# A change to a kernel

A Trainium2 kernel in raw Bass. Each change is traced through the code before it is run; then its result is given, and at the end why.

## The inputs

From the reference program:

~~~python
kernel_name = 'mk_adj_resnorm_d1_adj_r2_4f5836'
_drawn_inputs = setup_inputs
def setup_inputs(seed: int=0):
    np.random.seed(seed)
    _w = jnp.asarray
    def _rec_inputs():
        import jax
        import jax.numpy as jnp
        _gk = jax.random.key(seed)
        x = -0.0005207 + 1.001 * jax.random.normal(jax.random.fold_in(_gk, 1), (4096, 128), jnp.float32)
        _a = jax.random.bernoulli(jax.random.fold_in(_gk, 2), 0.000976562, (4096, 4096))
        _a = jnp.logical_or(_a, jnp.swapaxes(_a, -1, -2))
        _a = jnp.logical_or(_a, jnp.eye(4096, dtype=bool))
        adj = _a.astype(jnp.int32)
        return (x, adj)
    x, adj = _rec_inputs()
    def _L0_gnn_setup():
        import math
        import jax, jax.numpy as jnp
        import numpy as np
        N = 4096
        F_IN = 128
        F_OUT = 128
        key = jax.random.key(seed)
        ks = jax.random.split(key, 9)
        s = 1.0 / math.sqrt(F_IN)
        return {'x': jax.random.normal(ks[0], (N, F_IN), dtype=jnp.float32), 'adj': jax.random.randint(ks[1], (N, N), 0, 2, dtype=jnp.int32), 'Wq': jax.random.uniform(ks[2], (F_OUT, F_IN), jnp.float32, -s, s), 'bq': jax.random.uniform(ks[3], (F_OUT,), jnp.float32, -s, s), 'Wk': jax.random.uniform(ks[4], (F_OUT, F_IN), jnp.float32, -s, s), 'bk': jax.random.uniform(ks[5], (F_OUT,), jnp.float32, -s, s), 'Wv': jax.random.uniform(ks[6], (F_OUT, F_IN), jnp.float32, -s, s), 'bv': jax.random.uniform(ks[7], (F_OUT,), jnp.float32, -s, s)}
    _L0_gnn_all = _L0_gnn_setup()
    _L0_gnn_in = {k: v for k, v in _L0_gnn_all.items() if k in ('Wq', 'bq', 'Wk', 'bk', 'Wv', 'bv')}
    del _L0_gnn_all
    return {'x': x, 'adj': adj, 'L0_gnn_Wq': _L0_gnn_in['Wq'], 'L0_gnn_bq': _L0_gnn_in['bq'], 'L0_gnn_Wk': _L0_gnn_in['Wk'], 'L0_gnn_bk': _L0_gnn_in['bk'], 'L0_gnn_Wv': _L0_gnn_in['Wv'], 'L0_gnn_bv': _L0_gnn_in['bv']}
def setup_inputs(seed=0):
    import zlib
    import numpy as np
    out = dict(_drawn_inputs(seed))
    spreads = {}
    factors = {'L0_gnn_bq': 8.0, 'L0_gnn_bk': 8.0}
    for name, (base, spread) in spreads.items():
        noise = np.random.default_rng([zlib.crc32(name.encode()), seed]).standard_normal(out[name].shape)
        drawn = base * np.exp(spread * noise) if base else spread * noise
        out[name] = jnp.asarray(drawn.astype(out[name].dtype))
    for name, factor in factors.items():
        out[name] = (out[name] * factor).astype(out[name].dtype)
    return out
~~~

## The kernel

This version passes the check below. Parts that the changes do not touch are left out, as marked.

~~~python
import math
from contextlib import ExitStack
import concourse.bass as bass
from concourse import mybir
ALU = mybir.AluOpType
ACT = mybir.ActivationFunctionType
AX_X = mybir.AxisListType.X
F32 = mybir.dt.float32
F16 = mybir.dt.float16
I32 = mybir.dt.int32
P = 128
STEPS = 8
BANK = 512
PIECE = 2 * BANK
MASKED = -9000000000000000.0
EPS = 1e-5
LOG_P_SCALE = 15.0 * math.log(2.0)
DMA_COLS = (PIECE, PIECE)
BY_DMA = len(DMA_COLS)
FIRST_PE = sum(DMA_COLS) // BANK
PE_GROUPS = STEPS - FIRST_PE
T_AT = {4: 6, 5: 7, 6: 8, 7: 10}
PV_ORDER = (4, 5, 6, 0, 1, 7, 2, 3)
Q_AT = (8, 9, 10, 11, 12, 13, 14)
Q_BANK = (None, 1, 0, 1, 0, 2, 3, 2)
ROW_MOST = 2.0 ** 20
V_FIRST = 2
V_AT = {2: 3, 3: 4, 4: 5, 5: 6, 6: 7, 7: 8}
X_COPIES = (0, 1, 2, 4, 3, 5, 6, 7)
X_FIRST = 6
POOL_OPS = 11
LOW_PARTS = 4
LAST_OPS = 9
WARM_UP = 12
X_CHUNKS = ((0, 1), (1, 2), (2, 3), (3, 4), (4, 6), (6, 8))
HAS_ATT, HAS_Y, HAS_MEAN = 2, 5, 6
def attention_kernel(nc, x, adj, wq, bq, wk, bk, wv, bv, out):
    N, D = x.shape
    TILES = N // P
    PIECES = N // PIECE
    BLOCKS = BANK // P
    SCALE = float(D) ** -0.5
    VW = 2 * D
    assert D == P and N == STEPS * BANK and TILES % 2 == 0
    with ExitStack() as ctx:
        def sb(name, shape, dt):
            return ctx.enter_context(nc.sbuf_tensor(name, shape, dt))
        def psum(name, shape):
            return ctx.enter_context(nc.psum_tensor(name, shape, F32))
        def sem(name):
            return ctx.enter_context(nc.semaphore(name))
        ps_scores = [psum(f"ps_scores{n}", [P, PIECE]) for n in range(2)]
        ps_t = [psum(f"ps_t{n}", [P, BANK]) for n in range(2)]
        ps_out = [psum(f"ps_out{n}", [P, BANK]) for n in range(2)]
        x_rows = sb("x_rows", [P, TILES, D], F32)
        x_t = sb("x_t", [P, N], F32)
        w_rows = sb("w_rows", [P, 3, D], F32)
        w_qk = sb("w_qk", [P, D], F32)
        wv_t = sb("wv_t", [P, D], F32)
        bq_k = sb("bq_k", [P, 1], F32)
        bk_wide = sb("bk_wide", [P, P], F32)
        row_w = sb("row_w", [P, D], F32)
        row_b = sb("row_b", [P, 1], F32)
        row_raw = sb("row_raw", [P, TILES], F32)
        row_least = sb("row_least", [P, TILES], F32)
        row_neg = sb("row_neg", [P, TILES], F32)
        row_log = sb("row_log", [P, TILES], F32)
        row_const = sb("row_const", [P, 1], F32)
        row_prod = sb("row_prod", [P, 2, BLOCKS, D], F32)
        b_cols = sb("b_cols", [P, 2], F32)
        bv_rows = sb("bv_rows", [P, D], F32)
        ident = sb("ident", [P, P], F32)
        q_hi = sb("q_hi", [P, N], F16)
        q_lo = sb("q_lo", [P, N], F16)
        k_hi = sb("k_hi", [P, N], F16)
        k_lo = sb("k_lo", [P, N], F16)
        v_parts = sb("v_parts", [P, TILES, VW], F16)
        v_sb = sb("v_sb", [P, 2, BLOCKS, D], F32)
        adj_sb = [sb(f"adj{n}", [P, N], I32) for n in range(2)]
        mask_sb = [a[:, :].bitcast(F32) for a in adj_sb]
        s_sb = [sb(f"scores{n}", [P, N], F32) for n in range(2)]
# ... lines 82 to 112 left out
        w_in = sem("w_in")
        wv_in = sem("wv_in")
        b_in = sem("b_in")
        bv_in = sem("bv_in")
        x_in = [sem(f"x_in{n}") for n in range(len(X_CHUNKS))]
        consts_set = sem("consts_set")
        ident_set = sem("ident_set")
        wide_set = sem("wide_set")
        fold_ready = sem("fold_ready")
        fold_copied = sem("fold_copied")
        row_ready = sem("row_ready")
        row_copied = sem("row_copied")
        row_multiplied = sem("row_multiplied")
        row_summed = sem("row_summed")
        row_set = sem("row_set")
        wvt_ready = sem("wvt_ready")
        wvt_copied = sem("wvt_copied")
        xt_ready = sem("xt_ready")
        xt_copied = sem("xt_copied")
        k_hi_made = sem("k_hi_made")
        k_lo_made = sem("k_lo_made")
        proj_ready = sem("proj_ready")
        proj_hi = sem("proj_hi")
        proj_lo = sem("proj_lo")
        v_ready = sem("v_ready")
        v_copied = sem("v_copied")
        v_lo = sem("v_lo")
# ... lines 140 to 177 left out
        def ps_xt(g):
            return ps_four[g if g < 4 else g % 2][:, :]
        ps_fold = ps_scores[1]
        FOLD, FOLD_B, WV, ROW, ROW_B = (slice(a, b) for a, b in ((0, D), (D, D + 1), (BANK, BANK + D), (2 * D, 3 * D),
                                                              (3 * D, 3 * D + 1)))
        def ps_q(g):
            return ps_scores[0][:, BANK:PIECE] if g == 0 else ps_four[Q_BANK[g]][:, :]
        def wait_x_copied(engine, g):
            engine.wait_ge(xt_copied, X_COPIES.index(g) + 1)
        def wait_x_free(engine, g):
            wait_x_copied(engine, g)
            engine.wait_ge(k_lo_made, g + 1)
        def wait_x_in(engine, g):
            for n, (begin, end) in enumerate(X_CHUNKS):
                if begin <= g < end:
                    engine.wait_ge(x_in[n], 16)
        def q_at(t):
            return [1 + Q_AT.index(t)] if t in Q_AT else []
        def v_at(t):
            return [g for g in V_AT if V_AT[g] == t]
        def ps_v(g):
            return ps_out[g % 2]
        def pv_count(i, g):
            return STEPS * i + PV_ORDER.index(g) + 1
        def exp_count(i, c):
            return PIECES * i + c + 1
        def bank_of(s, g):
            return (PE_GROUPS * s + g - FIRST_PE) % 2
        LAST = TILES - 1
        LAST_PE = DMA_COLS[0] // BANK
# ... lines 208 to 220 left out
        def _(sp):
# ... lines 222 to 240 left out
            def period(p, n, head=True, turns_0=True, turns_1=True, stores=True, loads=True):
                if turns_1:
                    turn(p - 2, n, 1)
                if head:
                    load_half(p + 1, 1 - n, 1, False)
                if stores:
                    store(p - 4, n)
                if turns_0:
                    turn(p - 1, 1 - n, 0)
                if loads:
                    load_half(p + 2, n, 0, False)
# ... lines 252 to 268 left out
            sp.wait_ge(last_done, LAST_OPS)
            sp.dma_start(out_tiled[TILES - 1], y_out[:, 1, :]).then_inc(stored[1], 16)
            for n in range(2):
                sp.wait_ge(stored[n], 16 * (TILES // 2))
        @block.gpsimd
        def _(pool):
            nc.gpsimd.memset(ident[:, :], 0.0).then_inc(consts_set, 1)
            for n, value in enumerate((-1.0 / D, 1.0 / D, EPS, -0.5, -1.0)):
                nc.gpsimd.memset(stat_consts[:, n:n + 1], value).then_inc(consts_set, 1)
            nc.gpsimd.memset(row_const[:, 0:1], LOG_P_SCALE).then_inc(consts_set, 1)
            pool.wait_ge(consts_set, 7)
            nc.gpsimd.affine_select(out=ident[:, :], in_=ident[:, :], compare_op=ALU.not_equal, fill=1.0,
                                    base=0, pattern=[[-1, P]], channel_multiplier=1).then_inc(ident_set, 1)
            def row_terms(g):
                pool.wait_ge(row_copied, 2)
                wait_x_in(pool, g)
                if g >= 2:
                    pool.wait_ge(row_summed, 3 * g - 5)
                for b in range(BLOCKS):
                    last = nc.gpsimd.tensor_tensor(row_prod[:, g % 2, b, :], x_rows[:, g * BLOCKS + b, :], row_w[:, :], ALU.mult)
                last.then_inc(row_multiplied, 1)
            def row_logs(g):
                rows = slice(g * BLOCKS, (g + 1) * BLOCKS)
                pool.wait_ge(row_summed, 3 * g + 3)
                nc.gpsimd.tensor_tensor(row_log[:, rows], row_const[:, 0:1].to_broadcast([P, BLOCKS]), row_neg[:, rows],
                                        ALU.subtract).then_inc(row_set, 1)
            row_terms(0)
            row_terms(1)
            for g in range(STEPS):
                pool.wait_ge(v_copied, 2 * g + 2)
                for h in range(2):
                    part = slice(g * BLOCKS + 2 * h, g * BLOCKS + 2 * h + 2)
                    last = nc.gpsimd.tensor_tensor(v_parts[:, part, 0:D], v_sb[:, g % 2, 2 * h:2 * h + 2],
                                                   v_parts[:, part, D:2 * D], ALU.subtract)
                last.then_inc(v_lo, 1)
                if g == 1:
                    row_logs(0)
            def low_rows(i, s, c):
                pool.wait_ge(rows_hi, BY_DMA * i + c + 1)
                w = DMA_COLS[c]
                for b in range(LOW_PARTS):
                    cols = slice(b * w // LOW_PARTS, (b + 1) * w // LOW_PARTS)
                    last = nc.gpsimd.tensor_tensor(p_rows[c][:, w:][:, cols], s_sb[s][:, c * PIECE:c * PIECE + w][:, cols],
                                                   p_rows[c][:, 0:w][:, cols], ALU.subtract)
                last.then_inc(rows_lo, 1)
            def finish_att(i, s, done, base):
                pool.wait_ge(att_ready, i + 1)
                nc.gpsimd.tensor_tensor(att_sum[:, s, :], att2[:, s, 0:D], att2[:, s, D:2 * D], ALU.add).then_inc(done, 1)
                pool.wait_ge(done, base + 1)
                nc.gpsimd.tensor_tensor(att[:, s, :], att_sum[:, s, :], bv_rows[:, :], ALU.add).then_inc(done, 1)
            def finish_y(i, s, done, base):
# ... lines 320 to 333 left out
            def finish_norm(i, s, done, base, first):
                one = slice(s, s + 1)
                pool.wait_ge(sqsum_ready, i + 1)
                nc.gpsimd.tensor_tensor(var[:, one], sq_sum[:, one], stat_consts[:, 1:2], ALU.mult).then_inc(done, 1)
                pool.wait_ge(done, base + 8)
                nc.gpsimd.tensor_tensor(var_eps[:, one], var[:, one], stat_consts[:, 2:3], ALU.add).then_inc(done, 1)
                pool.wait_ge(done, base + 9)
                nc.gpsimd.tensor_tensor(rstd[:, one], var_eps[:, one], stat_consts[:, 3:4], ALU.pow).then_inc(done, 1)
                pool.wait_ge(done, base + 10)
                if not first:
                    pool.wait_ge(stored[s], 8 * (i - s))
                nc.gpsimd.tensor_tensor(y_out[:, s, :], centred[:, s, :], rstd[:, one].to_broadcast([P, D]),
                                        ALU.mult).then_inc(done, 1)
            def period(p, n, has_rows=True, has_end=True, first=False):
                base = POOL_OPS * (p - 3)
                if has_end:
                    finish_att(p - 3, 1 - n, pool_done, base)
                if has_rows:
                    low_rows(p - 1, 1 - n, 0)
                if has_end:
                    finish_y(p - 3, 1 - n, pool_done, base)
                    finish_mean(p - 3, 1 - n, pool_done, base)
                if has_rows:
                    low_rows(p - 1, 1 - n, 1)
                if has_end:
                    finish_norm(p - 3, 1 - n, pool_done, base, first)
            period(1, 1, has_end=False)
            period(2, 0, has_end=False)
            row_terms(2)
            pool.wait_ge(bv_in, 16)
            for p in range(3, 10):
                period(p, p % 2, first=p < 5)
                row_logs(p - 2)
                if p < 8:
                    row_terms(p)
            with pool.Fori(5, TILES // 2) as pair:
                for n in range(2):
                    period(2 * pair + n, n)
            finish_att(LAST - 2, 1, late_done[1], 0)
# ... lines 373 to 379 left out
            finish_norm(LAST - 1, 0, late_done[0], 0, False)
            pool.wait_ge(last_done, 8)
            nc.gpsimd.tensor_tensor(rstd[:, 1:2], var_eps[:, 1:2], stat_consts[:, 3:4], ALU.pow).then_inc(last_rstd, 1)
        @block.scalar
        def _(act):
            act.dma_start(w_rows[:, 0, :], wq).then_inc(w_in, 16)
            act.dma_start(w_rows[:, 1, :], wk).then_inc(w_in, 16)
            act.dma_start(b_cols[:, 0:1], bq.rearrange("(p a) -> p a", a=1)).then_inc(b_in, 16)
            act.dma_start(b_cols[:, 1:2], bk.rearrange("(p a) -> p a", a=1)).then_inc(b_in, 16)
            act.dma_start(w_rows[:, 2, :], wv).then_inc(wv_in, 16)
            def copy_x(g):
                act.wait_ge(xt_ready, g + 1)
                nc.scalar.activation(x_t[:, g * BANK:(g + 1) * BANK], ps_xt(g), ACT.Copy).then_inc(xt_copied, 1)
            def late_copy_x(g):
                act.wait_ge(k_lo_made, g + 1)
                nc.scalar.activation(x_t[:, g * BANK:(g + 1) * BANK], ps_xt(g), ACT.Copy).then_inc(xt_copied, 1)
            def high_of_k(g):
                act.wait_ge(xt_ready, g + 1)
                nc.scalar.activation(k_hi[:, g * BANK:(g + 1) * BANK], ps_xt(g), ACT.Copy).then_inc(k_hi_made, 1)
            def high_of_q(g):
                act.wait_ge(proj_ready, g + 1)
                act.wait_ge(fold_copied, 2)
                nc.scalar.activation(q_hi[:, g * BANK:(g + 1) * BANK], ps_q(g), ACT.Identity, bias=bq_k[:, 0:1]).then_inc(proj_hi, 1)
            def copy_v(g):
                act.wait_ge(v_ready, g + 1)
                if g >= 2:
                    act.wait_ge(v_lo, g - 1)
                v = ps_v(g)[:, :].rearrange("p (b d) -> p b d", d=D)
                nc.scalar.activation(v_sb[:, g % 2], v, ACT.Copy).then_inc(v_copied, 1)
                nc.scalar.activation(v_parts[:, g * BLOCKS:(g + 1) * BLOCKS, D:2 * D], v, ACT.Copy).then_inc(v_copied, 1)
            copy_x(0)
            high_of_k(0)
            high_of_k(1)
            high_of_q(0)
            high_of_k(2)
            high_of_k(3)
            late_copy_x(1)
            act.wait_ge(wvt_ready, 1)
            nc.scalar.activation(wv_t[:, :], ps_fold[:, WV], ACT.Copy).then_inc(wvt_copied, 1)
            late_copy_x(2)
            for g in range(4, STEPS):
                if g == 5:
# ... lines 422 to 425 left out
                high_of_k(g)
            def exp_piece(i, s, c, first):
                if c == 0:
                    act.wait_ge(max_ready, i + 1)
                    if not first:
                        act.wait_ge(recip_ready, i - 1)
                cols = slice(c * PIECE, (c + 1) * PIECE)
                nc.scalar.activation(s_sb[s][:, cols], s_sb[s][:, cols], ACT.Exp,
# ... lines 434 to 467 left out
            def period(p, n, has_1=True, has_2=True, has_3=True, warm=True):
                for j in range(STEPS):
                    if not warm and j % 2 == 1 and has_1:
                        exp_piece(p - 1, 1 - n, j // 2, True)
                    if not warm:
                        for g in v_at(STEPS * p + j):
                            copy_v(g)
                        for m in q_at(STEPS * p + j):
                            high_of_q(m)
                    for g in range(FIRST_PE, STEPS):
                        if T_AT[g] + 1 == j + STEPS and has_2:
                            high_part(p - 2, n, g, not warm and p == 2)
                        if T_AT[g] + 1 == j and has_1:
                            high_part(p - 1, 1 - n, g, not warm and p == 1)
                    if j == 2 and has_1:
                        high_rows(p - 1, 1 - n, 0, not warm and p == 1)
                    if j == 6 and has_1:
                        high_rows(p - 1, 1 - n, 1, not warm and p == 1)
                    if warm and j % 2 == 1 and has_1:
                        exp_piece(p - 1, 1 - n, j // 2, False)
                    if j == 1 and has_3:
                        attention(p - 3, 1 - n)
                    if j == 3 and has_3:
                        elu_exp(p - 3, 1 - n, pool_done, POOL_OPS * (p - 3))
                    if j == 5 and has_3:
                        row_sum(p - 3, 1 - n, pool_done, POOL_OPS * (p - 3))
                    if j == 7 and has_3:
                        square_sum(p - 3, 1 - n, pool_done, POOL_OPS * (p - 3))
# ... lines 496 to 519 left out
            square_sum(LAST - 1, 0, late_done[0], 0)
            act.wait_ge(last_done, 3)
            nc.scalar.activation(exp_neg[:, 1, :], neg[:, 1, :], ACT.Exp).then_inc(last_exp, 1)
        @block.vector
        def _(dve):
            def low_of_q(g):
                cols = slice(g * BANK, (g + 1) * BANK)
                dve.wait_ge(proj_hi, g + 1)
                nc.vector.scalar_tensor_tensor(out=q_lo[:, cols], in0=ps_q(g), scalar=bq_k[:, 0:1],
                                               in1=q_hi[:, cols], op0=ALU.add, op1=ALU.subtract).then_inc(proj_lo, 1)
            def row_sums(g):
                rows = slice(g * BLOCKS, (g + 1) * BLOCKS)
                dve.wait_ge(row_multiplied, g + 1)
                nc.vector.tensor_reduce(row_raw[:, rows], row_prod[:, g % 2], AX_X, ALU.add).then_inc(row_summed, 1)
                dve.wait_ge(row_summed, 3 * g + 1)
                nc.vector.tensor_scalar(row_least[:, rows], row_raw[:, rows], row_b[:, 0:1], ROW_MOST, ALU.add,
                                        ALU.min).then_inc(row_summed, 1)
                dve.wait_ge(row_summed, 3 * g + 2)
                nc.vector.tensor_scalar(row_neg[:, rows], row_least[:, rows], -ROW_MOST, -1.0, ALU.max,
                                        ALU.mult).then_inc(row_summed, 1)
            def low_of_k(g):
                cols = slice(g * BANK, (g + 1) * BANK)
                dve.wait_ge(k_hi_made, g + 1)
                nc.vector.tensor_tensor(k_lo[:, cols], ps_xt(g), k_hi[:, cols], ALU.subtract).then_inc(k_lo_made, 1)
            def mask_piece(i, s, c):
                cols = slice(c * PIECE, (c + 1) * PIECE)
                dve.wait_ge(adj_in[s][c // 2], 8 * (i - s) + 16)
                nc.vector.tensor_scalar(mask_sb[s][:, cols], adj_sb[s][:, cols], 0.0, MASKED / SCALE,
                                        ALU.is_le, ALU.mult).then_inc(mask_ready, 1)
            def masked_piece(i, s, c, first):
                cols = slice(c * PIECE, (c + 1) * PIECE)
                if not first:
# ... lines 552 to 561 left out
            def row_max(i, s):
                dve.wait_ge(masked_ready, PIECES * (i + 1))
                nc.vector.tensor_reduce(max_raw[:, s:s + 1], max_parts[:, s, :], AX_X, ALU.max,
                                        negate=True).then_inc(max_found, 1)
                dve.wait_ge(max_found, i + 1)
                dve.wait_ge(row_set, i // BLOCKS + 1 if isinstance(i, int) else STEPS)
                nc.vector.scalar_tensor_tensor(out=neg_max[:, s:s + 1], in0=row_neg[:, bass.ds(i, 1)], scalar=max_raw[:, s:s + 1],
                                               in1=row_log[:, bass.ds(i, 1)], op0=ALU.add, op1=ALU.add).then_inc(max_ready, 1)
            def low_part(i, s, g):
                k = g - FIRST_PE
                dve.wait_ge(phi_ready, PE_GROUPS * i + k + 1)
                nc.vector.tensor_tensor(p_lo[:, k, :], ps_t[bank_of(s, g)][:, :], p_hi[:, k, :],
                                        ALU.subtract).then_inc(plo_ready, 1)
            def reciprocal(i, s):
                dve.wait_ge(exp_done, PIECES * (i + 1))
                nc.vector.tensor_reduce(p_sum[:, s:s + 1], p_sums[:, s, :], AX_X, ALU.add).then_inc(psum_found, 1)
                dve.wait_ge(psum_found, i + 1)
                nc.vector.reciprocal(recip[:, s:s + 1], p_sum[:, s:s + 1]).then_inc(recip_ready, 1)
            def late_high_part(g):
                k = g - FIRST_PE
# ... lines 582 to 623 left out
            def period(p, n, has_scores=True, has_1=True, has_2=True, warm=True, makes_mask=True, rows_at={}):
                for j in range(STEPS):
                    for g in range(FIRST_PE, STEPS):
                        if T_AT[g] + 1 == j + STEPS and has_2:
                            low_part(p - 2, n, g)
                        if T_AT[g] + 1 == j and has_1:
                            low_part(p - 1, 1 - n, g)
                    if j % 2 == 1 and has_scores:
                        masked_piece(p, n, j // 2, not warm and p < 2)
                    if j == 7 and has_scores:
                        row_max(p, n)
                    if j == 1 and has_2:
                        reciprocal(p - 2, n)
                    if has_scores and not warm and p == 0 and j in (1, 3):
                        low_of_k(X_FIRST + j // 2)
                    if has_scores and not warm and p == 0:
                        for c in ((1,), (2, 3), (), ())[j // 2] if j % 2 == 1 else ():
                            mask_piece(0, 0, c)
                        for c in ((), (), (0,), (1, 2))[j // 2] if j % 2 == 1 else ():
                            mask_piece(1, 1, c)
                    elif has_scores:
                        if j == 1:
                            mask_piece(p, n, 3)
                        if j in (3, 5, 7) and makes_mask:
                            mask_piece(p + 1, 1 - n, j // 2 - 1)
                    if j in rows_at:
                        row_sums(rows_at[j])
                    if not warm:
                        for m in q_at(STEPS * p + j):
                            low_of_q(m)
            dve.wait_ge(fold_ready, 1)
            nc.vector.tensor_copy(w_qk[:, :], ps_fold[:, FOLD]).then_inc(fold_copied, 1)
            dve.wait_ge(fold_ready, 2)
            nc.vector.tensor_copy(bq_k[:, 0:1], ps_fold[:, FOLD_B]).then_inc(fold_copied, 1)
            low_of_k(0)
            dve.wait_ge(b_in, 16 * 2)
            nc.vector.tensor_copy(bk_wide[:, :], b_cols[:, 1:2].to_broadcast([P, P])).then_inc(wide_set, 1)
            low_of_k(1)
            low_of_q(0)
            low_of_k(2)
            dve.wait_ge(row_ready, 1)
            nc.vector.tensor_scalar(row_w[:, :], ps_fold[:, ROW], SCALE, None, ALU.mult).then_inc(row_copied, 1)
            nc.vector.tensor_scalar(row_b[:, 0:1], ps_fold[:, ROW_B], SCALE, None, ALU.mult).then_inc(row_copied, 1)
            for g in range(3, X_FIRST):
                low_of_k(g)
            row_sums(0)
            mask_piece(0, 0, 0)
            period(0, 0, has_1=False, has_2=False, warm=False)
            period(1, 1, has_2=False, warm=False)
            for p in range(2, 10):
                period(p, p % 2, rows_at={4: p - 1} if p <= STEPS else {})
            with dve.Fori(5, TILES // 2 - 1) as pair:
                for n in range(2):
                    period(2 * pair + n, n)
            period(TILES - 2, 0)
# ... lines 679 to 692 left out
        def _(pe):
            def project_q(g):
                users = [m for m in range(1, g) if Q_BANK[m] == Q_BANK[g]]
                if g == 0:
                    pe.wait_ge(fold_copied, 1)
                elif users:
                    pe.wait_ge(proj_lo, users[-1] + 1)
                elif Q_BANK[g] < 2:
                    wait_x_free(pe, 6 + Q_BANK[g])
                else:
                    pe.wait_ge(v_copied, 2 * (6 + Q_BANK[g] - 2) + 2)
                wait_x_copied(pe, g)
                nc.tensor.matmul(ps_q(g), w_qk[:, :], x_t[:, g * BANK:(g + 1) * BANK],
                                 start=True, stop=True).then_inc(proj_ready, 1)
            def project_v(g):
                if g < 2:
                    wait_x_free(pe, 2 + g)
                    pe.wait_ge(wvt_copied, 1)
                else:
                    pe.wait_ge(v_copied, 2 * g - 2)
                wait_x_copied(pe, g)
                for b in range(BLOCKS):
                    t = g * BLOCKS + b
                    last = nc.tensor.matmul(ps_v(g)[:, b * D:(b + 1) * D], x_t[:, t * P:(t + 1) * P], wv_t[:, :],
                                            start=True, stop=True)
                last.then_inc(v_ready, 1)
            def transpose_x(g):
                wait_x_in(pe, g)
                if g >= 4:
                    wait_x_free(pe, g % 2 if g < 6 else g - 2)
                for b in range(BLOCKS):
                    last = nc.tensor.transpose(ps_xt(g)[:, b * P:(b + 1) * P], x_rows[:, g * BLOCKS + b, :], ident[:, :])
                last.then_inc(xt_ready, 1)
            pe.wait_ge(ident_set, 1)
            for n in range(WARM_UP):
                nc.tensor.transpose(ps_t[1][:, n % BLOCKS * P:(n % BLOCKS + 1) * P], ident[:, :], ident[:, :])
            transpose_x(0)
            pe.wait_ge(w_in, 16 * 2)
            nc.tensor.matmul(ps_fold[:, FOLD], w_rows[:, 0, :], w_rows[:, 1, :], start=True, stop=True).then_inc(fold_ready, 1)
            transpose_x(1)
            pe.wait_ge(b_in, 16 * 2)
            pe.wait_ge(fold_copied, 1)
            nc.tensor.matmul(ps_fold[:, FOLD_B], w_rows[:, 1, :], b_cols[:, 0:1], start=True, stop=True).then_inc(fold_ready, 1)
            project_q(0)
            transpose_x(2)
            pe.wait_ge(wv_in, 16)
            nc.tensor.transpose(ps_fold[:, WV], w_rows[:, 2, :], ident[:, :]).then_inc(wvt_ready, 1)
            transpose_x(3)
            pe.wait_ge(wide_set, 1)
            pe.wait_ge(fold_copied, 2)
            nc.tensor.matmul(ps_fold[:, ROW], bk_wide[:, :], w_rows[:, 0, :], start=True, stop=True)
            nc.tensor.matmul(ps_fold[:, ROW_B], bk_wide[:, :], b_cols[:, 0:1], start=True, stop=True).then_inc(row_ready, 1)
            transpose_x(4)
            def scores(i, j, first):
                c = j // 2
                place = ps_scores[c % 2][:, j % 2 * BANK:(j % 2 + 1) * BANK]
                cols = slice(j * BANK, (j + 1) * BANK)
                rows = bass.ds(i * P, P)
                if j % 2 == 0 and not (first and c < 2):
                    pe.wait_ge(masked_ready, PIECES * i + c - 1)
                if first:
                    pe.wait_ge(k_lo_made, j + 1)
                    if j == 0:
                        pe.wait_ge(proj_lo, 1)
                    if j == 2:
                        pe.wait_ge(wvt_copied, 1)
                        pe.wait_ge(fold_copied, 2)
                        pe.wait_ge(row_copied, 2)
                nc.tensor.matmul(place, q_hi[:, rows], k_hi[:, cols], start=True, stop=False)
                nc.tensor.matmul(place, q_hi[:, rows], k_lo[:, cols], start=False, stop=False)
                last = nc.tensor.matmul(place, q_lo[:, rows], k_hi[:, cols], start=False, stop=True)
                if j % 2 == 1:
                    last.then_inc(scores_ready, 1)
            def transposes(i, s, g, first):
                k = g - FIRST_PE
                bank = bank_of(s, g)
# ... lines 769 to 773 left out
                for b in range(BLOCKS):
                    kb = g * BLOCKS + b
                    last = nc.tensor.transpose(ps_t[bank][:, b * P:(b + 1) * P], s_sb[s][:, kb * P:(kb + 1) * P], ident[:, :])
                last.then_inc(pt_ready, 1)
            def values(i, s, g, first):
                if g >= FIRST_PE:
# ... lines 780 to 782 left out
                if g == PV_ORDER[0] and not first:
                    pe.wait_ge(att_ready, i - 1)
                if first:
                    pe.wait_ge(v_copied, 2 * STEPS)
                    pe.wait_ge(v_lo, STEPS)
                for b in range(BLOCKS):
                    k = g * BLOCKS + b
                    if g >= FIRST_PE:
# ... lines 791 to 797 left out
                    last = nc.tensor.matmul(ps_out[s][:, D:2 * D], low, v_parts[:, k, D:2 * D],
                                            start=False, stop=(g == PV_ORDER[-1] and b == BLOCKS - 1))
                last.then_inc(pv_done, 1)
            def last_transposes(g):
                pe.wait_ge(exp_done, exp_count(LAST, g // 2))
# ... lines 803 to 823 left out
            def period(p, n, has_scores=True, has_1=True, has_2=True, warm=True, first=False):
                for j in range(STEPS):
                    if has_scores:
                        scores(p, j, not warm and p == 0)
                    if not warm:
                        if p == 0 and j == 1:
                            transpose_x(5)
                        if p == 0 and j == 3:
                            for g in range(V_FIRST):
                                project_v(g)
                                transpose_x(X_FIRST + g)
                        for g in v_at(STEPS * p + j):
                            project_v(g)
                        for m in q_at(STEPS * p + j):
                            project_q(m)
                    for g in range(FIRST_PE, STEPS):
                        if T_AT[g] == j + STEPS and has_2:
                            transposes(p - 2, n, g, False)
                        if T_AT[g] == j and has_1:
                            transposes(p - 1, 1 - n, g, not warm)
                    if has_2:
                        values(p - 2, n, PV_ORDER[j], first)
            period(0, 0, has_1=False, has_2=False, warm=False)
            period(1, 1, has_2=False, warm=False)
            pe.wait_ge(proj_lo, STEPS)
            pe.wait_ge(v_lo, STEPS)
            period(2, 0, first=True)
            period(3, 1)
            with pe.Fori(2, TILES // 2) as pair:
# ... lines 853 to 869 left out
_INS = ["x", "adj", "L0_gnn_Wq", "L0_gnn_bq", "L0_gnn_Wk", "L0_gnn_bk", "L0_gnn_Wv", "L0_gnn_bv"]
def kernel(**inputs):
# ... lines 872 to 876 left out
    for name in _INS:
        a = _np.ascontiguousarray(inputs[name])
        arrays[f"in_{name}_dram"] = a
        args.append(nc.dram_tensor(f"in_{name}_dram", a.shape, mybir.dt.from_np(a.dtype), kind="ExternalInput").ap())
    out = nc.dram_tensor("out_0_dram", inputs["x"].shape, F32, kind="ExternalOutput").ap()
# ... lines 882 to 885 left out
~~~

## The check

Each version is built for the chip and then run in the instruction-level simulator with its race detector on. The run must end, and the outputs must be finite and agree with the reference within bounds. A version can fail by a data race, a semaphore race, a deadlock, NaN or inf, wrong values, a read of memory that it has not written, or a refusal by the build. The simulator fills memory that was never written with NaN and refuses most reads of bytes that still belong to an earlier tile.

## Change 1, to the kernel above

~~~diff
--- before.py
+++ after.py
@@ -24,8 +24,10 @@
 Q_AT = (8, 9, 10, 11, 12, 13, 14)
 Q_BANK = (None, 1, 0, 1, 0, 2, 3, 2)
 ROW_MOST = 2.0 ** 20
+V_TILES = 3
+V_GROUPS = 11
 V_FIRST = 2
-V_AT = {2: 3, 3: 4, 4: 5, 5: 6, 6: 7, 7: 8}
+V_AT = {2: 3, 3: 3, 4: 4, 5: 4, 6: 5, 7: 6, 8: 6, 9: 7, 10: 8}
 X_COPIES = (0, 1, 2, 4, 3, 5, 6, 7)
 X_FIRST = 6
 POOL_OPS = 11
@@ -56,17 +58,15 @@
         x_t = sb("x_t", [P, N], F32)
         w_rows = sb("w_rows", [P, 3, D], F32)
         w_qk = sb("w_qk", [P, D], F32)
-        wv_t = sb("wv_t", [P, D], F32)
+        wv_t = sb("wv_t", [P, D + 1], F32)
+        b_rows = sb("b_rows", [2, D], F32)
         bq_k = sb("bq_k", [P, 1], F32)
         bk_wide = sb("bk_wide", [P, P], F32)
-        row_w = sb("row_w", [P, D], F32)
         row_b = sb("row_b", [P, 1], F32)
-        row_raw = sb("row_raw", [P, TILES], F32)
-        row_least = sb("row_least", [P, TILES], F32)
+        row_free = sb("row_free", [P, TILES], F32)
         row_neg = sb("row_neg", [P, TILES], F32)
         row_log = sb("row_log", [P, TILES], F32)
         row_const = sb("row_const", [P, 1], F32)
-        row_prod = sb("row_prod", [P, 2, BLOCKS, D], F32)
         b_cols = sb("b_cols", [P, 2], F32)
         bv_rows = sb("bv_rows", [P, D], F32)
         ident = sb("ident", [P, P], F32)
@@ -75,7 +75,7 @@
         k_hi = sb("k_hi", [P, N], F16)
         k_lo = sb("k_lo", [P, N], F16)
         v_parts = sb("v_parts", [P, TILES, VW], F16)
-        v_sb = sb("v_sb", [P, 2, BLOCKS, D], F32)
+        v_sb = sb("v_sb", [P, 2, V_TILES, D + 1], F32)
         adj_sb = [sb(f"adj{n}", [P, N], I32) for n in range(2)]
         mask_sb = [a[:, :].bitcast(F32) for a in adj_sb]
         s_sb = [sb(f"scores{n}", [P, N], F32) for n in range(2)]
@@ -113,6 +113,8 @@
         w_in = sem("w_in")
         wv_in = sem("wv_in")
         b_in = sem("b_in")
+        b_ready = sem("b_ready")
+        b_copied = sem("b_copied")
         bv_in = sem("bv_in")
         x_in = [sem(f"x_in{n}") for n in range(len(X_CHUNKS))]
         consts_set = sem("consts_set")
@@ -122,8 +124,8 @@
         fold_copied = sem("fold_copied")
         row_ready = sem("row_ready")
         row_copied = sem("row_copied")
-        row_multiplied = sem("row_multiplied")
-        row_summed = sem("row_summed")
+        row_added = sem("row_added")
+        row_held = sem("row_held")
         row_set = sem("row_set")
         wvt_ready = sem("wvt_ready")
         wvt_copied = sem("wvt_copied")
@@ -131,6 +133,7 @@
         xt_copied = sem("xt_copied")
         k_hi_made = sem("k_hi_made")
         k_lo_made = sem("k_lo_made")
+        k_lo_pool = sem("k_lo_pool")
         proj_ready = sem("proj_ready")
         proj_hi = sem("proj_hi")
         proj_lo = sem("proj_lo")
@@ -178,15 +181,20 @@
         def ps_xt(g):
             return ps_four[g if g < 4 else g % 2][:, :]
         ps_fold = ps_scores[1]
-        FOLD, FOLD_B, WV, ROW, ROW_B = (slice(a, b) for a, b in ((0, D), (D, D + 1), (BANK, BANK + D), (2 * D, 3 * D),
-                                                              (3 * D, 3 * D + 1)))
+        FOLD, FOLD_B, WR, ROW_B, WV, BIASES = (slice(a, b) for a, b in ((0, D), (D, D + 1), (D + 1, D + 2), (D + 2, D + 3),
+                                                                 (BANK, BANK + D), (BANK + D, BANK + D + 2)))
         def ps_q(g):
             return ps_scores[0][:, BANK:PIECE] if g == 0 else ps_four[Q_BANK[g]][:, :]
         def wait_x_copied(engine, g):
             engine.wait_ge(xt_copied, X_COPIES.index(g) + 1)
         def wait_x_free(engine, g):
             wait_x_copied(engine, g)
-            engine.wait_ge(k_lo_made, g + 1)
+            if g < X_FIRST:
+                engine.wait_ge(k_lo_made, g + 1)
+            else:
+                engine.wait_ge(k_hi_made, g + 1)
+        def v_tiles(g):
+            return range(V_TILES * g, min(V_TILES * (g + 1), TILES))
         def wait_x_in(engine, g):
             for n, (begin, end) in enumerate(X_CHUNKS):
                 if begin <= g < end:
@@ -195,8 +203,11 @@
             return [1 + Q_AT.index(t)] if t in Q_AT else []
         def v_at(t):
             return [g for g in V_AT if V_AT[g] == t]
+        ROW_GROUPS = ((0, V_TILES), (V_TILES, TILES))
+        def row_group(i):
+            return 1 if isinstance(i, int) and i < V_TILES else len(ROW_GROUPS)
         def ps_v(g):
-            return ps_out[g % 2]
+            return ps_out[g % 2][:, 0:len(v_tiles(g)) * (D + 1)].rearrange("p (b d) -> p b d", d=D + 1)
         def pv_count(i, g):
             return STEPS * i + PV_ORDER.index(g) + 1
         def exp_count(i, c):
@@ -279,29 +290,32 @@
             pool.wait_ge(consts_set, 7)
             nc.gpsimd.affine_select(out=ident[:, :], in_=ident[:, :], compare_op=ALU.not_equal, fill=1.0,
                                     base=0, pattern=[[-1, P]], channel_multiplier=1).then_inc(ident_set, 1)
-            def row_terms(g):
-                pool.wait_ge(row_copied, 2)
-                wait_x_in(pool, g)
-                if g >= 2:
-                    pool.wait_ge(row_summed, 3 * g - 5)
-                for b in range(BLOCKS):
-                    last = nc.gpsimd.tensor_tensor(row_prod[:, g % 2, b, :], x_rows[:, g * BLOCKS + b, :], row_w[:, :], ALU.mult)
-                last.then_inc(row_multiplied, 1)
-            def row_logs(g):
-                rows = slice(g * BLOCKS, (g + 1) * BLOCKS)
-                pool.wait_ge(row_summed, 3 * g + 3)
-                nc.gpsimd.tensor_tensor(row_log[:, rows], row_const[:, 0:1].to_broadcast([P, BLOCKS]), row_neg[:, rows],
-                                        ALU.subtract).then_inc(row_set, 1)
-            row_terms(0)
-            row_terms(1)
-            for g in range(STEPS):
+            def row_logs(n):
+                tiles = slice(*ROW_GROUPS[n])
+                pool.wait_ge(row_held, n + 1)
+                nc.gpsimd.tensor_tensor(row_log[:, tiles], row_const[:, 0:1].to_broadcast([P, tiles.stop - tiles.start]),
+                                        row_neg[:, tiles], ALU.subtract).then_inc(row_set, 1)
+            def low_of_k(g):
+                cols = slice(g * BANK, (g + 1) * BANK)
+                wait_x_copied(pool, g)
+                pool.wait_ge(k_hi_made, g + 1)
+                nc.gpsimd.tensor_tensor(k_lo[:, cols], x_t[:, cols], k_hi[:, cols], ALU.subtract).then_inc(k_lo_pool, 1)
+            pool.wait_ge(row_copied, 2)
+            for g in range(V_GROUPS):
+                tiles = v_tiles(g)
+                n = len(tiles)
                 pool.wait_ge(v_copied, 2 * g + 2)
-                for h in range(2):
-                    part = slice(g * BLOCKS + 2 * h, g * BLOCKS + 2 * h + 2)
-                    last = nc.gpsimd.tensor_tensor(v_parts[:, part, 0:D], v_sb[:, g % 2, 2 * h:2 * h + 2],
-                                                   v_parts[:, part, D:2 * D], ALU.subtract)
+                for part in (slice(0, 2), slice(2, n))[0:n - 1]:
+                    to = slice(tiles[0] + part.start, tiles[0] + part.stop)
+                    last = nc.gpsimd.tensor_tensor(v_parts[:, to, 0:D], v_sb[:, g % 2, part, 0:D], v_parts[:, to, D:2 * D],
+                                                   ALU.subtract)
+                nc.gpsimd.tensor_tensor(row_free[:, tiles[0]:tiles[0] + n],
+                                        v_sb[:, g % 2, 0:n, D:D + 1].rearrange("p b a -> p (b a)"),
+                                        row_b[:, 0:1].to_broadcast([P, n]), ALU.add).then_inc(row_added, 1)
                 last.then_inc(v_lo, 1)
-                if g == 1:
+                if g < STEPS - X_FIRST:
+                    low_of_k(X_FIRST + g)
+                if g == 2:
                     row_logs(0)
             def low_rows(i, s, c):
                 pool.wait_ge(rows_hi, BY_DMA * i + c + 1)
@@ -358,15 +372,13 @@
                 if has_end:
                     finish_norm(p - 3, 1 - n, pool_done, base, first)
             period(1, 1, has_end=False)
+            row_logs(1)
             period(2, 0, has_end=False)
-            row_terms(2)
             pool.wait_ge(bv_in, 16)
-            for p in range(3, 10):
-                period(p, p % 2, first=p < 5)
-                row_logs(p - 2)
-                if p < 8:
-                    row_terms(p)
-            with pool.Fori(5, TILES // 2) as pair:
+            period(3, 1, first=True)
+            period(4, 0, first=True)
+            period(5, 1)
+            with pool.Fori(3, TILES // 2) as pair:
                 for n in range(2):
                     period(2 * pair + n, n)
             finish_att(LAST - 2, 1, late_done[1], 0)
@@ -384,8 +396,8 @@
         def _(act):
             act.dma_start(w_rows[:, 0, :], wq).then_inc(w_in, 16)
             act.dma_start(w_rows[:, 1, :], wk).then_inc(w_in, 16)
-            act.dma_start(b_cols[:, 0:1], bq.rearrange("(p a) -> p a", a=1)).then_inc(b_in, 16)
-            act.dma_start(b_cols[:, 1:2], bk.rearrange("(p a) -> p a", a=1)).then_inc(b_in, 16)
+            act.dma_start(b_rows[0:1, :], bq.rearrange("(a d) -> a d", a=1)).then_inc(b_in, 16)
+            act.dma_start(b_rows[1:2, :], bk.rearrange("(a d) -> a d", a=1)).then_inc(b_in, 16)
             act.dma_start(w_rows[:, 2, :], wv).then_inc(wv_in, 16)
             def copy_x(g):
                 act.wait_ge(xt_ready, g + 1)
@@ -404,9 +416,11 @@
                 act.wait_ge(v_ready, g + 1)
                 if g >= 2:
                     act.wait_ge(v_lo, g - 1)
-                v = ps_v(g)[:, :].rearrange("p (b d) -> p b d", d=D)
-                nc.scalar.activation(v_sb[:, g % 2], v, ACT.Copy).then_inc(v_copied, 1)
-                nc.scalar.activation(v_parts[:, g * BLOCKS:(g + 1) * BLOCKS, D:2 * D], v, ACT.Copy).then_inc(v_copied, 1)
+                    act.wait_ge(row_added, g - 1)
+                tiles = v_tiles(g)
+                nc.scalar.activation(v_sb[:, g % 2, 0:len(tiles), :], ps_v(g), ACT.Copy).then_inc(v_copied, 1)
+                nc.scalar.activation(v_parts[:, tiles[0]:tiles[0] + len(tiles), D:2 * D], ps_v(g)[:, :, 0:D],
+                                     ACT.Copy).then_inc(v_copied, 1)
             copy_x(0)
             high_of_k(0)
             high_of_k(1)
@@ -415,7 +429,7 @@
             high_of_k(3)
             late_copy_x(1)
             act.wait_ge(wvt_ready, 1)
-            nc.scalar.activation(wv_t[:, :], ps_fold[:, WV], ACT.Copy).then_inc(wvt_copied, 1)
+            nc.scalar.activation(wv_t[:, 0:D], ps_fold[:, WV], ACT.Copy).then_inc(wvt_copied, 1)
             late_copy_x(2)
             for g in range(4, STEPS):
                 if g == 5:
@@ -527,16 +541,11 @@
                 dve.wait_ge(proj_hi, g + 1)
                 nc.vector.scalar_tensor_tensor(out=q_lo[:, cols], in0=ps_q(g), scalar=bq_k[:, 0:1],
                                                in1=q_hi[:, cols], op0=ALU.add, op1=ALU.subtract).then_inc(proj_lo, 1)
-            def row_sums(g):
-                rows = slice(g * BLOCKS, (g + 1) * BLOCKS)
-                dve.wait_ge(row_multiplied, g + 1)
-                nc.vector.tensor_reduce(row_raw[:, rows], row_prod[:, g % 2], AX_X, ALU.add).then_inc(row_summed, 1)
-                dve.wait_ge(row_summed, 3 * g + 1)
-                nc.vector.tensor_scalar(row_least[:, rows], row_raw[:, rows], row_b[:, 0:1], ROW_MOST, ALU.add,
-                                        ALU.min).then_inc(row_summed, 1)
-                dve.wait_ge(row_summed, 3 * g + 2)
-                nc.vector.tensor_scalar(row_neg[:, rows], row_least[:, rows], -ROW_MOST, -1.0, ALU.max,
-                                        ALU.mult).then_inc(row_summed, 1)
+            def hold_rows(n):
+                tiles = slice(*ROW_GROUPS[n])
+                dve.wait_ge(row_added, 1 if n == 0 else V_GROUPS)
+                nc.vector.tensor_scalar(row_neg[:, tiles], row_free[:, tiles], ROW_MOST, -ROW_MOST, ALU.min,
+                                        ALU.max).then_inc(row_held, 1)
             def low_of_k(g):
                 cols = slice(g * BANK, (g + 1) * BANK)
                 dve.wait_ge(k_hi_made, g + 1)
@@ -564,7 +573,7 @@
                 nc.vector.tensor_reduce(max_raw[:, s:s + 1], max_parts[:, s, :], AX_X, ALU.max,
                                         negate=True).then_inc(max_found, 1)
                 dve.wait_ge(max_found, i + 1)
-                dve.wait_ge(row_set, i // BLOCKS + 1 if isinstance(i, int) else STEPS)
+                dve.wait_ge(row_set, row_group(i))
                 nc.vector.scalar_tensor_tensor(out=neg_max[:, s:s + 1], in0=row_neg[:, bass.ds(i, 1)], scalar=max_raw[:, s:s + 1],
                                                in1=row_log[:, bass.ds(i, 1)], op0=ALU.add, op1=ALU.add).then_inc(max_ready, 1)
             def low_part(i, s, g):
@@ -634,8 +643,6 @@
                         row_max(p, n)
                     if j == 1 and has_2:
                         reciprocal(p - 2, n)
-                    if has_scores and not warm and p == 0 and j in (1, 3):
-                        low_of_k(X_FIRST + j // 2)
                     if has_scores and not warm and p == 0:
                         for c in ((1,), (2, 3), (), ())[j // 2] if j % 2 == 1 else ():
                             mask_piece(0, 0, c)
@@ -647,32 +654,33 @@
                         if j in (3, 5, 7) and makes_mask:
                             mask_piece(p + 1, 1 - n, j // 2 - 1)
                     if j in rows_at:
-                        row_sums(rows_at[j])
+                        hold_rows(rows_at[j])
                     if not warm:
                         for m in q_at(STEPS * p + j):
                             low_of_q(m)
+            dve.wait_ge(b_ready, 1)
+            nc.vector.tensor_copy(b_cols[:, :], ps_fold[:, BIASES]).then_inc(b_copied, 1)
             dve.wait_ge(fold_ready, 1)
             nc.vector.tensor_copy(w_qk[:, :], ps_fold[:, FOLD]).then_inc(fold_copied, 1)
+            dve.wait_ge(b_copied, 1)
+            nc.vector.tensor_copy(bk_wide[:, :], b_cols[:, 1:2].to_broadcast([P, P])).then_inc(wide_set, 1)
             dve.wait_ge(fold_ready, 2)
             nc.vector.tensor_copy(bq_k[:, 0:1], ps_fold[:, FOLD_B]).then_inc(fold_copied, 1)
+            nc.vector.tensor_scalar(wv_t[:, D:D + 1], ps_fold[:, WR], -SCALE, None, ALU.mult).then_inc(row_copied, 1)
             low_of_k(0)
-            dve.wait_ge(b_in, 16 * 2)
-            nc.vector.tensor_copy(bk_wide[:, :], b_cols[:, 1:2].to_broadcast([P, P])).then_inc(wide_set, 1)
             low_of_k(1)
             low_of_q(0)
             low_of_k(2)
             dve.wait_ge(row_ready, 1)
-            nc.vector.tensor_scalar(row_w[:, :], ps_fold[:, ROW], SCALE, None, ALU.mult).then_inc(row_copied, 1)
-            nc.vector.tensor_scalar(row_b[:, 0:1], ps_fold[:, ROW_B], SCALE, None, ALU.mult).then_inc(row_copied, 1)
+            nc.vector.tensor_scalar(row_b[:, 0:1], ps_fold[:, ROW_B], -SCALE, None, ALU.mult).then_inc(row_copied, 1)
             for g in range(3, X_FIRST):
                 low_of_k(g)
-            row_sums(0)
             mask_piece(0, 0, 0)
-            period(0, 0, has_1=False, has_2=False, warm=False)
-            period(1, 1, has_2=False, warm=False)
-            for p in range(2, 10):
-                period(p, p % 2, rows_at={4: p - 1} if p <= STEPS else {})
-            with dve.Fori(5, TILES // 2 - 1) as pair:
+            period(0, 0, has_1=False, has_2=False, warm=False, rows_at={5: 0})
+            period(1, 1, has_2=False, warm=False, rows_at={6: 1})
+            period(2, 0)
+            period(3, 1)
+            with dve.Fori(2, TILES // 2 - 1) as pair:
                 for n in range(2):
                     period(2 * pair + n, n)
             period(TILES - 2, 0)
@@ -700,21 +708,21 @@
                 elif Q_BANK[g] < 2:
                     wait_x_free(pe, 6 + Q_BANK[g])
                 else:
-                    pe.wait_ge(v_copied, 2 * (6 + Q_BANK[g] - 2) + 2)
+                    pe.wait_ge(v_copied, 2 * V_GROUPS)
                 wait_x_copied(pe, g)
                 nc.tensor.matmul(ps_q(g), w_qk[:, :], x_t[:, g * BANK:(g + 1) * BANK],
                                  start=True, stop=True).then_inc(proj_ready, 1)
             def project_v(g):
+                tiles = v_tiles(g)
                 if g < 2:
                     wait_x_free(pe, 2 + g)
                     pe.wait_ge(wvt_copied, 1)
+                    pe.wait_ge(row_copied, 1)
                 else:
                     pe.wait_ge(v_copied, 2 * g - 2)
-                wait_x_copied(pe, g)
-                for b in range(BLOCKS):
-                    t = g * BLOCKS + b
-                    last = nc.tensor.matmul(ps_v(g)[:, b * D:(b + 1) * D], x_t[:, t * P:(t + 1) * P], wv_t[:, :],
-                                            start=True, stop=True)
+                wait_x_copied(pe, tiles[-1] // BLOCKS)
+                for b, t in enumerate(tiles):
+                    last = nc.tensor.matmul(ps_v(g)[:, b, :], x_t[:, t * P:(t + 1) * P], wv_t[:, :], start=True, stop=True)
                 last.then_inc(v_ready, 1)
             def transpose_x(g):
                 wait_x_in(pe, g)
@@ -727,12 +735,15 @@
             for n in range(WARM_UP):
                 nc.tensor.transpose(ps_t[1][:, n % BLOCKS * P:(n % BLOCKS + 1) * P], ident[:, :], ident[:, :])
             transpose_x(0)
+            pe.wait_ge(b_in, 16 * 2)
+            nc.tensor.transpose(ps_fold[:, BIASES], b_rows[:, :], ident[0:2, 0:2]).then_inc(b_ready, 1)
             pe.wait_ge(w_in, 16 * 2)
             nc.tensor.matmul(ps_fold[:, FOLD], w_rows[:, 0, :], w_rows[:, 1, :], start=True, stop=True).then_inc(fold_ready, 1)
             transpose_x(1)
-            pe.wait_ge(b_in, 16 * 2)
+            pe.wait_ge(b_copied, 1)
             pe.wait_ge(fold_copied, 1)
-            nc.tensor.matmul(ps_fold[:, FOLD_B], w_rows[:, 1, :], b_cols[:, 0:1], start=True, stop=True).then_inc(fold_ready, 1)
+            nc.tensor.matmul(ps_fold[:, FOLD_B], w_rows[:, 1, :], b_cols[:, 0:1], start=True, stop=True)
+            nc.tensor.matmul(ps_fold[:, WR], w_rows[:, 0, :], b_cols[:, 1:2], start=True, stop=True).then_inc(fold_ready, 1)
             project_q(0)
             transpose_x(2)
             pe.wait_ge(wv_in, 16)
@@ -740,7 +751,7 @@
             transpose_x(3)
             pe.wait_ge(wide_set, 1)
             pe.wait_ge(fold_copied, 2)
-            nc.tensor.matmul(ps_fold[:, ROW], bk_wide[:, :], w_rows[:, 0, :], start=True, stop=True)
+            pe.wait_ge(row_copied, 1)
             nc.tensor.matmul(ps_fold[:, ROW_B], bk_wide[:, :], b_cols[:, 0:1], start=True, stop=True).then_inc(row_ready, 1)
             transpose_x(4)
             def scores(i, j, first):
@@ -751,7 +762,10 @@
                 if j % 2 == 0 and not (first and c < 2):
                     pe.wait_ge(masked_ready, PIECES * i + c - 1)
                 if first:
-                    pe.wait_ge(k_lo_made, j + 1)
+                    if j < X_FIRST:
+                        pe.wait_ge(k_lo_made, j + 1)
+                    else:
+                        pe.wait_ge(k_lo_pool, j + 1 - X_FIRST)
                     if j == 0:
                         pe.wait_ge(proj_lo, 1)
                     if j == 2:
@@ -783,8 +797,8 @@
                 if g == PV_ORDER[0] and not first:
                     pe.wait_ge(att_ready, i - 1)
                 if first:
-                    pe.wait_ge(v_copied, 2 * STEPS)
-                    pe.wait_ge(v_lo, STEPS)
+                    pe.wait_ge(v_copied, 2 * V_GROUPS)
+                    pe.wait_ge(v_lo, V_GROUPS)
                 for b in range(BLOCKS):
                     k = g * BLOCKS + b
                     if g >= FIRST_PE:
@@ -846,7 +860,7 @@
             period(0, 0, has_1=False, has_2=False, warm=False)
             period(1, 1, has_2=False, warm=False)
             pe.wait_ge(proj_lo, STEPS)
-            pe.wait_ge(v_lo, STEPS)
+            pe.wait_ge(v_lo, V_GROUPS)
             period(2, 0, first=True)
             period(3, 1)
             with pe.Fori(2, TILES // 2) as pair:
~~~

### Trace

1. The diff in order.
 - Constants: V goes from 8 groups of 4 tiles to `V_GROUPS = 11` groups of `V_TILES = 3`; new `V_AT`.
 - SBUF: `wv_t` [P, 129], `b_rows` [2, 128], `row_free`, `v_sb` [P, 2, 3, 129]; `row_w`, `row_raw`, `row_least`, `row_prod` go.
 - Semaphores: `b_ready`, `b_copied`, `row_added`, `row_held`, `k_lo_pool` added; two removed.
 - `ps_fold` columns: FOLD 0-127, FOLD_B 128, WR 129, ROW_B 130; WV 512-639, BIASES 640-641.
 - `wait_x_free` takes `k_hi_made` for g 6 and 7. `ps_v` gives 387 columns.
 - Pool: row terms become an add beside V; `low_of_k` 6 and 7 move there.
 - Act: bias rows loaded, `copy_v` reshaped. Vector: `hold_rows`, bias copies. Tensor: bias transpose, WR matmul, V groups, new waits.

2. Tile ranges: group 0 is tiles 0-2, group 5 is 15-17, group 10 is `range(30, 32)`, two tiles. 3*129 = 387 fp32 fits a 512-column bank. `V_AT` covers 2 to 10 and `V_FIRST` covers 0 and 1. Order by t: 3 gives 2, 3; 4 gives 4, 5; 5 gives 6; 6 gives 7, 8; 7 gives 9; 8 gives 10. All 11 are issued in order.

3. Does each projection see its x_t? `wait_x_copied(pe, tiles[-1] // BLOCKS)`: group 2 (tiles 6-8) waits for chunk 2, index 2 in X_COPIES, value 3. Group 5 (15-17) waits for chunk 4, value 4, while chunk 3 has index 4, value 5. Tile 15 lies in chunk 3, whose copy is later than chunk 4's. Is chunk 3's copy covered? Group 4 covers tiles 12-14, chunk 3, and waits `xt_copied >= 5` earlier on the tensor queue. Group 5 comes after it, so tile 15 is covered. Group 2's tile 7 is in chunk 1, value 2, below 3. Group 10 (30, 31) is chunk 7, value 8. Closed.

4. Deadlock by t. At p=0, j=3 the order is project_v(0), transpose_x(6), project_v(1), transpose_x(7), then v groups 2 and 3. Group 2 waits `v_copied >= 2`, group 3 `>= 4` and chunk 2. Group 1 waits `wait_x_free(pe, 3)`, so xt_copied 5 and k_lo_made 4. Act's stream for copies is partly cut around g == 5, but the old kernel had these same waits. transpose_x(6) waits `wait_x_free(pe, 4)`; `transpose_x(7)` waits for 5, k_lo_made 6.
 Act runs high_of_k 6 and 7, then its period. In act's period 0, `copy_v` runs at j=3 for 2 and 3, at j=4 for 4 and 5. Copies 0 and 1 lie in the left-out lines 422-425 or near them. Act `copy_v(3)` waits `v_lo >= 2` and `row_added >= 2`.

5. Pool order: group 0: waits v_copied 2, subtractions, row add, then `low_of_k(6)`, which waits `xt_copied >= 7` and `k_hi_made >= 7`. X_COPIES.index(6) = 6. Where is copy_x(6) issued by act? If x copy 6 came only after copy_v(2), is there a cycle? copy_v(2) needs v_lo 1, incremented before low_of_k(6). copy_v(3) needs v_lo 2, which follows low_of_k(6), which needs copy 6. The copies for 4, 3, 5, 6, 7 must come in printed order; the loop head `if g == 5:` and lines 422-425 hide them. Formerly project_v(6) at t=7 needed copy 6, and `late_copy_x(6)` would wait k_lo_made >= 7, made by vector at period 0 j=1.

6. That gives a sharper question: `late_copy_x(g)` waits `act.wait_ge(k_lo_made, g + 1)`. The increments of `k_lo_made` now come only from the vector `low_of_k` for g 0 to 5, total 6. If copies 6 and 7 use `late_copy_x`, the wait for 7 never ends. The diff touches no line of the left-out 422-425 or 434-467, and no hunk alters how copies 6 and 7 are issued. If they use `copy_x(g)`, which waits only `xt_ready`, nothing is stuck. The passing code fits both; in X_COPIES copy 3 follows 4, consistent with 4 by `copy_x` inside the loop, before `high_of_k`. The printed lines decide neither, so no fault is grounded here. With `copy_x` before `high_of_k` for g 4 to 7, copies 6 and 7 precede act's period, and pool's low_of_k(6) needs only transpose 6. transpose_x(6) comes after project_v(0) and does not need pool. No cycle with copy_v(3).

7. Freeing PSUM for g 6 and 7: users are `project_q(2)`, bank 0, `wait_x_free(pe, 6)`: xt_copied 7 and k_hi_made 7, and `project_q(1)`, bank 1, `wait_x_free(pe, 7)`: xt_copied 8 and k_hi_made 8. Pool reads x_t, not PSUM, so both PSUM readers are covered. GpSimd cannot touch PSUM; its operands here, x_t, k_hi, v_sb, v_parts and row_b among them, are all SBUF.
 Numerically x_t is the fp32 copy of the same data, so k_lo is unchanged.

8. `scores` for p=0, j=6 waits `k_lo_pool >= 1`, j=7 `>= 2`. Pool group 1 needs v_copied 4, from project_v(1) at j=3 on tensor, before j=6. Act must run copy_v(0) and copy_v(1) without scores j=6: in old code their place preceded j=3's copies. `row_copied >= 2` on pool comes from vector before period 0. Vector's `row_ready` arrives on tensor before transpose_x(4). Closed.
 Later scores i≥1 read k_lo 6-7 after those waits on the same queue.

9. `ps_fold` bank 0: FOLD, FOLD_B, WR, ROW_B, all `start=True`. Each start clears bits, not data, and nothing accumulates later. Bank conflicts: FOLD_B is written after `fold_copied 1`, so vector has finished reading FOLD. Vector next reads FOLD_B and WR after `fold_ready >= 2`, incremented on WR, after the in-order FOLD_B matmul. ROW_B waits `fold_copied 2` and `row_copied 1`, covering both reads. ROW_B's read at row_ready; scores j=2 waits row_copied 2.
 Bank 1: BIASES transpose at 640, vector reads after b_ready. WV transpose is issued after project_q(0), behind `b_copied >= 1`, so the read is done. Act reads WV after wvt_ready; scores j=2 waits wvt_copied. Closed.

10. Does the first vector copy race FOLD? `b_cols` copy reads bank 1; FOLD writes bank 0. Different banks. The transpose [2, 128] with `ident[0:2, 0:2]` outputs [128, 2]; operands fp32, start partition 0. `b_rows` written by two DMAs, both counted by b_in 32. The row form `(a d) -> a d` is [1, 128], matching. bq enters row 0, so column 0; bk column 1, as before.

11. `b_cols[:, 1:2]` readers: bk_wide waits b_copied; WR matmul waits b_copied on tensor. WR = Wq^T bk as [d, 1], placed in wv_t column D scaled by -SCALE. Old row_w was bk·Wq spread over partitions: x·row_w, then + row_b, clipped, negated. Now row_free = -SCALE(x·Wq^T bk + bk·bq), clipped symmetrically. Same row_neg. ROW_B column needs bk_wide (waits wide_set). Closed.
 Is `wv_t` column D written before V matmuls? `row_copied >= 1` on groups 0 and 1, later groups behind them.

12. row_copied is incremented by vector twice; waits 1 and 2 on one producing queue, whose completions are in order: the second also waits row_ready, which depends on the first. `row_held` 1 and 2, `row_added` by pool alone. `hold_rows(0)` at p=0 j=5 waits row_added 1; row_set 1 comes from pool at g == 2, after low_of_k(7). row_max(0) at j=7 on vector needs it: pool group 2 needs v_copied 6, from act copy_v(2) at j=3. Fine.

13. `v_lo` is incremented on `last`, the subtraction, which is issued before the row add but gets its increment attached afterwards in Python. Other code does the same within one instruction. Here `last.then_inc(v_lo, 1)` attaches to the earlier object, so v_lo signals the subtractions only, and row_added covers the v_sb column. copy_v waits both. For two-part groups, the first subtraction (0:2) is covered only through Pool's order, as the two-half form already relied upon per core. For n=2, `[0:1]` gives only slice(0,2). n=3 gives a second of one tile. Shapes match.

14. `hold_rows(1)` at p=1, j=6 waits row_added 11. Group 10 is projected at t=8 (p=1, j=0), copied by act then. Pool reaches it before period(1). `row_logs(1)` follows pool period(1), whose low_rows need rows_hi for row 0, from act's p=1 exps of row 0, needing max_ready 1 only. row_max(1) at j=7 is `row_group(1) = 1`. row_max(2) also wants 1; row_max(3) wants 2. Pool's low_rows(0, c=1) needs act's high_rows at p=1 j=6. No cycle. Group 0 covers tiles 0-2 in both row_added 1 and ROW_GROUPS.

15. q waits: q 5 uses bank 2 at t=12: `v_copied >= 22`, group 10 copied at t=8. Vector low_of_q is unaffected. ps_out bank reuse by values first waits v_copied 22 and v_lo 11. project_v(0) into ps_out[0] waits x_free(2). v_sb slot g%2: copy_v(g) waits v_lo and row_added g-1. v_parts tile ranges are disjoint.

16. Loops: pool unrolls 3-5, then Fori(3) from p=6; `first` for p<5 matches before. Vector Fori(2, 15) starts at p=4; `row_group` on a symbolic i gives 2, and row_set max is 2. mask_piece(p+1) counts are formulaic. Space: row_prod's 4096 bytes and row_w go, so growth is negative.

17. Forecast: the riskiest access is pool's `low_of_k` on chunks 6 and 7, closed by `wait_x_copied`, `k_hi_made` and the `k_lo_pool` wait in scores. The residual doubt is the unseen issue of act's x copies 6 and 7. No printed line shows a fault, so a pass is expected.

Verdict before the run: it passes the check (chance of passing: 77 in 100).

### Result

The version passed the check. It also gave the right result on a Trainium2 chip.

## Why change 1 passed

A near version failed with a data race:

~~~text
RaceCondition: Single-core race (core 0)
WRITE(v_sb) without proper synchronization with prior op READ(v_sb) which is Pool instruction #16, but this WRITE is only synchronized with Pool instructions through #15.
Prior Instruction I-248 :  PL TensorTensor out=[dt.float32@row_free_set:[[32, 128], [1, 3]]] in=[dt.float32@v_sb_set+128:[[774, 128], [129, 3]], dt.float32@row_b_set:[[1, 128], [0, 3]]] op=AluOpType.add  update:S[row_added]++1
Current Instruction I-668 : ACT Activation wait:S[v_lo]>=1 out=[dt.float32@v_sb_set:[[774, 128], [1, 387]]] in=[dt.float32@ps_out0_set:[[512, 128], [1, 387]], 0, 1, 0] func=ActivationFunctionType.Copy  update:S[v_copied]++1
~~~

From that version to this one:

~~~diff
--- before.py
+++ after.py
@@ -417,4 +417,5 @@
                 if g >= 2:
                     act.wait_ge(v_lo, g - 1)
+                    act.wait_ge(row_added, g - 1)
                 tiles = v_tiles(g)
                 nc.scalar.activation(v_sb[:, g % 2, 0:len(tiles), :], ps_v(g), ACT.Copy).then_inc(v_copied, 1)
~~~

The place most easily broken is the reuse of a `v_sb` slot. For each V group Pool issues the subtractions, then a second kind of reader: the add into `row_free`, which reads column `D:D + 1` of the same slot. `last.then_inc(v_lo, 1)` stands after that add in the source, but `last` is the final subtraction, so `v_lo` says nothing about the add. `copy_v(2)` rewrites slot 0, all 387 columns, and of Pool's semaphores would otherwise wait only for `v_lo >= 1`.

The line that keeps it right is `act.wait_ge(row_added, g - 1)`: for g = 2 it asks for 1, which the add of group 0 raises on completion.

The near version lacked exactly this line. Its message names the pair: I-248, the Pool add reading `v_sb_set+128`, and I-668, the Activation writing `v_sb_set` with `wait:S[v_lo]>=1`, ordered with Pool only through #15 while the add is #16.

The deciding rule, from the code and the message: a wait on an instruction's semaphore orders nothing issued after that instruction. The Trainium skill's architecture overview agrees that engines synchronise only through semaphores. This version passed the check and was right on a chip; for the near version no chip run is shown.

The trace in hindsight. The forecast was right. Step 13 decided it: it saw that `last` is the subtraction, that "v_lo signals the subtractions only", and that `row_added` covers the `v_sb` column. Step 15 repeated both waits for slot `g%2`. Step 17 named Pool's `low_of_k` as the riskiest access instead; the near run shows that the slot reuse was at least as fragile.

Steps 4 to 6 rested on left-out lines for the issue of x copies 6 and 7 and of the first V copies. The pass settles that doubt: no wait for `k_lo_made >= 7` hangs the Activation queue.

To carry over. When a change adds a reader of a double-buffered slot after the instruction that carries the release semaphore, check which instruction object the increment is attached to, and that the slot's next writer also waits for the new reader.
